# A change to a kernel

A Trainium2 kernel in raw Bass. Each change is traced through the code before it is run; then its result is given, and at the end why.

## The inputs

From the reference program:

~~~python
kernel_name = 'mk_adaln_attn_ffn_d1_seqx_r4_5d9666'
~~~

The reference program's inputs, by name, type and shape:

~~~text
x: float32 [32, 64, 512]
itok_B_0_7: int32 [32]
itok_B_1_198: int32 [32]
L0_cond_weights: float32 [8, 64, 64]
L0_attn_Wq: float32 [2048, 512]
L0_attn_bq: float32 [2048]
L0_attn_Wk: float32 [512, 512]
L0_attn_bk: float32 [512]
L0_attn_Wv: float32 [512, 512]
L0_attn_bv: float32 [512]
L0_attn_Wo: float32 [512, 2048]
L0_cond2_weights: float32 [200, 64, 64]
L0_ffn_Wr: float32 [16, 512]
L0_ffn_br: float32 [16]
L0_ffn_W1: float32 [2048, 512]
L0_ffn_W2: float32 [512, 2048]
~~~

## The kernel

This version passes the check below. Parts that the changes do not touch are left out, as marked.

~~~python
import concourse.bass as bass
from concourse import mybir
from contextlib import ExitStack
F32 = mybir.dt.float32
F16 = mybir.dt.float16
I32 = mybir.dt.int32
U32 = mybir.dt.uint32
ALU = mybir.AluOpType
ACT = mybir.ActivationFunctionType
AX = mybir.AxisListType
B, C, T = 32, 64, 512
H, KVH, D = 16, 4, 128
GQ = H // KVH
NB, TOPK = 16, 4
KC = T // 128
GB = 8
NG = B // GB
TOK = GB * C
NP = GB // 2
# ... lines 20 to 24 left out
SQ_, SA_, SF_ = H + NP, KVH * NP, NP + 6 * NP
A_CR = 8
GS = NG - 1
NT = GS * NP
NS = NT * TOPK + NB
# ... lines 30 to 37 left out
def adaln_attn_ffn(nc, x_d, i1_d, i2_d, cw_d, cw2_d, wq_d, wk_d, wv_d, wo_d, bq_d, bk_d, bv_d,
                   wr_d, br_d, w1_d, w2_d, x1_d, mask_d, out_d):
    ctx = ExitStack()
    with ctx:
# ... lines 42 to 45 left out
        def sem(name):
            return ctx.enter_context(nc.semaphore(name))
        wa = sb("wa", [128, 2, KC, H * D], F16)
        wb = sb("wb", [128, 2, H, T], F16)
        wk = sb("wk", [128, 2, KC, KVH * D], F16)
        wv = sb("wv", [128, 2, KC, KVH * D], F16)
        wr = sb("wr", [128, 2, KC, NB], F16)
        wr32 = sb("wr32", [128, KC, NB], F32)
        bq = sb("bq", [128, H], F32)
        bq1 = sb("bq1", [128, H], F32)
# ... lines 56 to 62 left out
        rows = sb("rows", [128, 2, 2 * T], F16)
        xin = sb("xin", [128, 2, T], F32)
        xs = sb("xs", [128, 2, 2, T], F16)
        cw = sb("cw", [128, 2, 128], F32)
        cws = sb("cws", [128, 2, 2, 128], F16)
        hT = sb("hT", [128, 2, KC, TOK], F16)
# ... lines 69 to 71 left out
        sk = sb("sk", [128, 2, 2, KVH * D], F16)
        vsb = sb("vs", [128, 4 * KVH * DV], F16)
        vs = vsb[:].rearrange("p (s a h d) -> p s a h d", s=2, a=2, h=KVH)
        kv = sb("kv", [128, 2, GB, KVH, DV], F16)
        e = sb("e", [128, 2, TOK], F32)
        u = sb("u", [128, 2, TOK], F32)
        sq = sb("sq", [128, 2, 2, GB, GQ // 2, C, 2], F16)
        att = sb("att", [128, 2, 4, 128], F32)
        att16 = sb("att16", [128, 2, 2, 4, 128], F16)
        den = sb("den", [128, 4], F32)
        rden = sb("rden", [128, 4], F32)
        mids = sb("mids", [128, 2 * H * TOK], F16)
        mid_a = mids[:].rearrange("p (q m n) -> p q m n", q=SA_, m=8)
        mid_h = mids[:].rearrange("p (q a t s h) -> p q a t s h", q=SA_, a=2, t=2, h=2)
        xres = sb("xres", [128, 2, T], F32)
        w2s = (kv[:].rearrange("p a b j d -> p (a b j d)")[:, 0:H * T].rearrange("p (h t) -> p h t", h=H),
               sq[:].rearrange("p s a b t c h -> p (s a b t c h)").rearrange("p (h t) -> p h t", h=H))
        w2flat = (kv[:].rearrange("p a b j d -> p (a b j d)"),
                  sq[:].rearrange("p s a b t c h -> p (s a b t c h)"))
        hT2 = sk[:].rearrange("p s a (k t) -> p s a k t", k=KC)
# ... lines 92 to 96 left out
        turned_rows = (kvf[:, 0, :].bitcast(F16), kvf[:, 1, :].bitcast(F16), rows[:, 0, :], rows[:, 1, :])
        slot = sb("slot", [128, NT, TOPK], U32)
        tri = sb("tri", [128, 128], F16)
        ones = sb("ones", [128, 128], F16)
        id16 = sb("id16", [128, 128], F16)
# ... lines 102 to 104 left out
        mask = sb("mask", [128, NP, NB], F16)
# ... lines 106 to 111 left out
        tabf = sb("tabf", [128, 1], F16)
        tab = wr32[0:1, :, :].rearrange("p k n -> p (k n)").bitcast(I32)
        eq = ku[:, 0:128].bitcast(F16).rearrange("p (t k n) -> p t k n", t=NP, k=TOPK)
# ... lines 115 to 117 left out
        lg = ku[:, 128:192].rearrange("p (t n) -> p t n", t=NP)
        top = ku[:, 192:224].rearrange("p (t k) -> p t k", t=NP)
        topi = ku[:, 224:256].bitcast(U32).rearrange("p (t k) -> p t k", t=NP)
        topf = ku[:, 256:288].rearrange("p (t k) -> p t k", t=NP)
        need4 = ku[:, 128:192].rearrange("p (t n) -> p t n", t=NP)
# ... lines 123 to 128 stand in the diff
        vsf = vsb[:, 0:2048].bitcast(F32).rearrange("p (s f) -> p s f", s=2)
        att16f = att16[:].rearrange("p s a t d -> p (s a t d)").bitcast(F32).rearrange("p (s f) -> p s f", s=2)
        x1k = (att[:, 0, :, :].rearrange("p t d -> p (t d)"), att[:, 1, :, :].rearrange("p t d -> p (t d)"),
               att16f[:, 0, :], att16f[:, 1, :])
        xT = tuple(r.rearrange("p (j t) -> p j t", j=8) for r in turned_rows) + tuple(mid_a[:, NP * c, :, :] for c in range(4))
        eg = e
        hs = u[:].rearrange("p s t -> p (s t)").bitcast(F16).rearrange("p (s a t) -> p s a t", s=2, a=2)
# ... lines 136 to 138 left out
        cb = ((midf[:, 1, :], midf[:, 2, :], midf[:, 3, :], midf[:, 5, :], midf[:, 6, :]),
              (midf[:, 7, :], midf[:, 9, :], midf[:, 10, :], midf[:, 11, :], midf[:, 13, :]),
              (midf[:, 14, :], midf[:, 15, :], xsf[:, 0, :], xsf[:, 1, :], xres[:, 0, :]))
        xg_d = nc.dram_tensor("xg_dram", [ROWS, 2 * T], F16, kind="Internal").ap()
# ... lines 143 to 171 left out
        sk_lo = sem("sk_lo")
        vs_hi = sem("vs_hi")
        vs_lo = sem("vs_lo")
# ... lines 175 to 177 left out
        q_free = [sem(f"q_free{i}") for i in range(2)]
        e_ready = sem("e_ready")
        e_hi = sem("e_hi")
        e_free = sem("e_free")
        heads_free = sem("heads_free")
# ... lines 183 to 190 stand in the diff
        pool_late = sem("pool_late")
        hT2_hi = sem("hT2_hi")
        hT2_lo = sem("hT2_lo")
        rows_in = [sem(f"rows_in{i}") for i in range(NP)]
# ... lines 195 to 201 left out
        scat = [sem(f"scat{i}") for i in range(NP)]
        tab_own = sem("tab_own")
        filled = sem("filled")
        state_set = sem("state_set")
# ... lines 206 to 251 left out
        UNITS += [(2, k, j) for j in range(KVH) for k in range(0, KC, 2)] + [(3, h, 0) for h in range(0, H, 2)]
        W_Q, W_O, W_ALL = 4, 12, 20
        S_1, S_ALL = 8, 16
# ... lines 255 to 266 left out
        def _(sp):
            for q in stored:
                sp.sem_inc(q, 16)
            sp.dma_start(idx[0:1, 0, :], i1_d.rearrange("(a n) -> a n", a=1)).then_inc(idx_in[0], 16)
            def load_x(layer, g, p):
                n = seq(layer, g, p)
                s = n % 2
                src, w_d, m = (x_d, cw_d, 8) if layer == 0 else (x1_d, cw2_d, 200)
                t = g * GB + 2 * p
                if n >= 2:
                    sp.wait_ge(x_lo, n - 1)
                if layer == 1 and g < GS:
                    sp.wait_ge(stored[s], 16 * (2 * g + p // 2 + 2))
                if layer == 0 or g < GS:
                    sp.dma_start(xin[:, s, :], src[t:t + 2, :, :].rearrange("b c t -> (b c) t")).then_inc(x_in[s], 16)
                if n == 0:
                    sp.wait_ge(idx_in[0], 16)
                    sp.wait_ge(pool_consts, 1)
                for h in range(1 if n < 2 else 2):
                    i = sp.value_load(idx[0:1, layer, t + h:t + h + 1], min_val=0, max_val=m - 1)
                    sp.dma_start(cw[64 * h:64 * h + 64, s, 64 * h:64 * h + 64],
                                 w_d[bass.ds(i, 1), :, :].rearrange("a c d -> (a c) d")).then_inc(x_in[s], 16)
            def load_res(g, p):
                s = p % 2
                t = g * GB + 2 * p
                if g == GS and p >= 2:
# ... lines 293 to 298 stand in the diff
                t = g * GB + 2 * p
                sp.wait_ge(q_free[s], (SQ_ // 2) * g + H // 2 + p // 2 + 2)
                sp.dma_start(x1_d[t:t + 2, :, :].rearrange("b c t -> (b c) t"), xres[:, s, :]).then_inc(stored[s], 16)
# ... lines 302 to 342 stand in the diff
                load_x(1, g, 0)
                load_res(g, 3)
                store(g, 2)
# ... lines 346 to 357 stand in the diff
                for t in range(4, NX):
                    load_slots(t)
                load_res(g, 3)
                load_x(1, g, 2)
                load_x(1, g, 3)
            def load_weights(q):
                w, rows_, cols = UNITS[2 * q]
                w_d = (wk_d, wv_d, wq_d, wo_d)[w]
                if q >= 4:
                    sp.wait_ge(w_lo, 2 * (q - 3))
                sp.dma_start(wstage[:, 4 * (q % 4):4 * (q % 4) + 4, :],
                             w_d[rows_ * 128:(rows_ + 4) * 128, cols * 512:(cols + 1) * 512]
                             .rearrange("(k p) n -> p k n", p=128)).then_inc(w_in[q % 4], 16)
            load_x(0, 0, 0)
            load_x(0, 0, 1)
            load_weights(1)
            for n, (b_sb, b_d) in enumerate(((bk1, bk_d), (bv, bv_d))):
                sp.dma_start(b_sb[:], b_d.rearrange("(a n) -> a n", a=1).to_broadcast([128, 512])).then_inc(bias_in, 16)
                load_x(0, 0, 2 + n)
            sp.dma_start(bq[:], bq_d).then_inc(consts_in, 16)
            sp.dma_start(brb[:], br_d.rearrange("(a n) -> a n", a=1).to_broadcast([128, NB])).then_inc(consts_in, 16)
            sp.dma_start(wr32[:], wr_d.rearrange("(k p) n -> p k n", p=128)).then_inc(consts_in, 16)
            for q in range(2, 10):
                load_weights(q)
            sp.dma_start(idx[0:1, 1, :], i2_d.rearrange("(a n) -> a n", a=1)).then_inc(idx_in[1], 16)
# ... lines 383 to 390 stand in the diff
                    sp.wait_ge(o_free, NP * GS + 2)
                elif t >= NX:
                    sp.wait_ge(w1_done, (t - NX) // 4 + 1)
                sp.dma_start_transpose(xT[t % NX], xg_d[128 * t:128 * t + 128, :]).then_inc(x_ld[t % NX], 16)
            def store_slots(t):
                if t % 2 == 0:
                    sp.wait_ge(y_act, t // 2 + 1)
                else:
                    sp.wait_ge(y_dve, t // 2 + 1)
                sp.dma_start(y_d[128 * t:128 * t + 128, :], yb[t % 4]).then_inc(y_st[t % 4], 16)
            def store_dense(p):
                sp.wait_ge(fin, p + 1)
                t = GS * GB + 2 * p
                sp.dma_start(out_d[t:t + 2, :, :].rearrange("b c t -> (b c) t"), x1k[p]).then_inc(fin_st, 16)
            first_body()
            for g in range(1, NG - 1):
                body(g)
            last_body(NG - 1)
# ... lines 409 to 417 left out
            sp.wait_ge(fin_st, 16 * NP)
            for c in range(NC):
                sp.wait_ge(out_st[c], 16 * (NT // NC))
        @block.gpsimd
        def _(pool):
# ... lines 423 to 429 left out
            def late_consts():
                pool.affine_select(out=id16[:], in_=ones[:], compare_op=ALU.is_equal, fill=0.0, base=0,
                                   pattern=[[1, 128]], channel_multiplier=-1).then_inc(pool_late, 1)
                pool.affine_select(out=tri[:], in_=ones[:], compare_op=ALU.is_gt, fill=0.0, base=0,
# ... lines 434 to 436 left out
                pool.affine_select(out=owner[:], in_=iota[:], compare_op=ALU.is_equal, fill=0.0, base=0,
                                   pattern=[[1, NB]], channel_multiplier=-1).then_inc(pool_late, 1)
            def x_split(layer, g, p):
# ... lines 440 to 442 left out
                pool.tensor_tensor(xs[:, s, 1, :], x1k[p] if (layer, g) == (1, GS) else xin[:, s, :], xs[:, s, 0, :], ALU.subtract)
                pool.tensor_tensor(cws[:, s, 1, :], cw[:, s, :], cws[:, s, 0, :], ALU.subtract).then_inc(x_lo, 1)
            def kv_split(g, p):
                s = p % 2
                pool.wait_ge(sk_hi, g * NP + p + 1)
                pool.tensor_tensor(sk[:, s, 1, :], kf, sk[:, s, 0, :], ALU.subtract).then_inc(sk_lo, 1)
                pool.wait_ge(vs_hi, g * NP + p + 1)
                pool.tensor_tensor(vs[:, s, 1, :, 0:D], vf.rearrange("p (h d) -> p h d", h=KVH),
                                   vs[:, s, 0, :, 0:D], ALU.subtract).then_inc(vs_lo, 1)
            def scatter(m):
                p = m % NP
                if m == 0:
                    pool.wait_ge(filled, 16 * NS)
                pool.wait_ge(placed, m // NP + 1)
                pool.wait_ge(rows_in[p], 16 * (m // NP + 1))
                for k in range(TOPK):
                    pool.indirect_dma_start(xg_d, bass.IndirectOffsetOnAxis(ap=slot[:, m, k:k + 1], axis=0),
                                            turned_rows[p], None).then_inc(scat[p], 16)
# ... lines 461 to 487 left out
            for p in range(NP):
                x_split(1, GS, p)
            def mask_rows():
# ... lines 491 to 493 left out
                pool.wait_ge(st_lo, S_ALL)
# ... lines 495 to 498 left out
            def gather(m):
# ... lines 500 to 502 left out
                if m == 0:
                    pool.wait_ge(o_free, NP * NG + 1)
                    pool.wait_ge(q_free[0], (SQ_ // 2) * NG + 1)
# ... lines 506 to 522 left out
        def _(act):
# ... lines 524 to 532 left out
            def constants():
# ... lines 534 to 536 left out
                nc.scalar.activation(wr[:, 0, :, :], wr32[:], ACT.Copy).then_inc(act_consts, 1)
            def x_high(layer, g, p):
                n = seq(layer, g, p)
                s = n % 2
                if (layer, g) == (1, GS):
                    act.wait_ge(x_in[s], 48 * ((seq(1, GS, 0) // 2)) + 32 * (p // 2 + 1))
                    act.wait_ge(q_free[s], (SQ_ // 2) * g + H // 2 + p // 2 + 2)
# ... lines 544 to 547 left out
                nc.scalar.activation(xs[:, s, 0, :], x1k[p] if (layer, g) == (1, GS) else xin[:, s, :], ACT.Copy)
                nc.scalar.activation(cws[:, s, 0, :], cw[:, s, :], ACT.Copy).then_inc(x_hi, 1)
            def cond_high(g, p):
                act.wait_ge(cond_done, seq(0, g, p) + 1)
                if g:
                    act.wait_ge(q_done, H * g)
                nc.scalar.activation(hT[:, 0, :, p * 128:(p + 1) * 128], F[p % 2][:].rearrange("p (k n) -> p k n", k=KC),
                                     ACT.Copy).then_inc(hT_hi, 1)
            def cond2_high(m):
                s = m % 2
                act.wait_ge(cond_done, seq(1, m // NP, m % NP) + 1)
                if m % NP >= 2:
                    act.wait_ge(routed, m - 1)
                    act.wait_ge(rows_in[m % NP - 2], 16 * (m // NP + 1))
                nc.scalar.activation(hT2[:, s, 0, :, :], F[0][:].rearrange("p (k n) -> p k n", k=KC),
                                     ACT.Copy).then_inc(hT2_hi, 1)
            def cond3_high(p):
# ... lines 565 to 582 stand in the diff
            def k_expo(g, p, f, order=STEADY):
                act.wait_ge(f_read, f + read(order, "k", p))
                if g or p:
                    act.wait_ge(sk_lo, g * NP + p)
                if g >= 2 and p == 0:
                    act.wait_ge(scat[0], 64 * (g - 1))
                nc.scalar.activation(kf, ku[:], ACT.Exp, bias=negone[:]).then_inc(k_exp, 1)
            def k_high(g, p):
# ... lines 591 to 594 left out
                if g >= 2 and p < 2:
                    act.wait_ge(routed, NP * (g - 1))
                    act.wait_ge(rows_in[2 + p], 16 * (g - 1))
                nc.scalar.activation(sk[:, s, 0, :], kf, ACT.Copy).then_inc(sk_hi, 1)
            def v_high(g, p, f, order=STEADY):
                s = p % 2
                act.wait_ge(f_read, f + read(order, "v", p))
                nc.scalar.activation(vs[:, s, 0, :, 0:D], vf.rearrange("p (h d) -> p h d", h=KVH),
                                     ACT.Copy).then_inc(vs_hi, 1)
            def kvprod_high(g, p, order=STEADY, n0=0, n1=4):
                for n in range(n0, n1):
                    jj, b = n // 2, n % 2
                    act.wait_ge(kv_done, 4 * (g * NP + p) + n + 1)
                    act.wait_ge(heads_free, SA_ * g + A_CR)
                    nc.scalar.activation(kv[:, 0, 2 * p + b, 2 * jj:2 * jj + 2, :],
                                         bank(order, ("kv", p, n))[0][:, 0:2 * DV].rearrange("p (j d) -> p j d", j=2), ACT.Copy).then_inc(kv_hi, 1)
            def q_read(g, h):
                s = h % 2
                act.wait_ge(q_done, H * g + h + 1)
                act.wait_ge(e_free, H * g + h + 1)
                nc.scalar.activation(e[:, s, :], Q[s][:], ACT.Exp, bias=bq[:, h:h + 1], scale=1.0 / WS)
                nc.scalar.activation(u[:, s, :], Q[s][:], ACT.Identity, bias=bq1[:, h:h + 1],
                                     scale=1.0 / WS).then_inc(q_free[s], 1)
            def q_high(g, h):
                act.wait_ge(e_ready, H * g + h + 1)
                act.wait_ge(heads_free, SA_ * g + 4 * (h // GQ) - 4 + A_CR)
# ... lines 621 to 637 stand in the diff
                b = v % 4
                if v >= 4:
                    act.wait_ge(st_lo, v - 3)
                elif b == 0:
                    act.wait_ge(k_done, NP * NG)
                elif b == 2:
                    act.wait_ge(v_done, NP * NG)
# ... lines 645 to 647 left out
            def late_high(v):
# ... lines 649 to 652 left out
                if v == 0:
                    act.wait_ge(q_done, H * NG)
                if v == S_1:
                    act.wait_ge(heads_free, SA_ * NG + A_CR)
                nc.scalar.activation(late_unit_at(v, 0), stages[b], ACT.Copy, scale=WS).then_inc(st_hi, 1)
            def wide_part(g):
# ... lines 659 to 662 left out
                for h in range(H):
                    q_read(g, h)
                    if h:
                        q_high(g, h - 1)
                    if g == 0 and h < W_ALL - W_O:
# ... lines 668 to 675 stand in the diff
                        if h in (14, 15):
                            x_high(0, g + 1, h - 12)
                    if g == 0:
                        continue
                    if h == 1:
                        cond2_high(m)
                    elif h == 2:
# ... lines 683 to 723 stand in the diff
                for p in (2, 3):
                    k_expo(g + 1, p, f)
                    k_high(g + 1, p)
                    v_high(g + 1, p, f)
                    kvprod_high(g + 1, p - 1)
                kvprod_high(g + 1, 3)
            def last_body(g):
                for v in range(4):
# ... lines 732 to 760 stand in the diff
                for v in range(v0, v1):
                    act.wait_ge(w_in[v // 2 % 4], 16 * (v // 8 + 1))
                    c = 2 * v % 16
                    nc.scalar.activation(unit_at(v, 0), wstage[:, c:c + 2, :], ACT.Copy, scale=WS).then_inc(w_hi, 1)
            x_high(0, 0, 0)
# ... lines 766 to 792 left out
            for g in range(NG - 1):
                body(g, (g + 1) * SF_)
            last_body(NG - 1)
            def gelu(q):
# ... lines 797 to 800 left out
                else:
                    act.wait_ge(e_free, H * NG + 2)
# ... lines 803 to 806 left out
                nc.scalar.activation(hs[:, s, 0, :], eg[:, s, :], ACT.Copy).then_inc(hs_hi, 1)
            def y_evict(q):
                for t in (4 * q, 4 * q + 2):
# ... lines 810 to 812 left out
                    nc.scalar.activation(yb[t % 4], YB[t % NY], ACT.Copy, scale=1.0 / WS).then_inc(y_act, 1)
            def dense_high(i):
                act.wait_ge(d_masked, i + 1)
                if i == 0:
                    act.wait_ge(o_free, NP * NG + 1)
                nc.scalar.activation(hd[:, 0, i, :], ed[:, i % 2, :], ACT.Copy).then_inc(d_hi, 1)
# ... lines 819 to 828 left out
            for q in range(NQ + 1):
# ... lines 830 to 835 left out
                if q == 1:
                    cond3_high(0)
                    x_high(1, GS, 2)
# ... lines 839 to 851 left out
        def _(dve):
            ctx.enter_context(nc.allow_low_precision(reason="whole numbers, exact in these types"))
            for q in q_free:
                dve.sem_inc(q, 1)
            dve.sem_inc(e_free, 2)
            dve.sem_inc(m_free, 2)
# ... lines 858 to 864 left out
            nc.vector.memset(rows[:, 0, :], 0.0).then_inc(state_set, 1)
# ... lines 866 to 869 left out
            nc.vector.memset(scan[:], 0.0).then_inc(state_set, 1)
# ... lines 871 to 874 left out
            def router_low():
                dve.wait_ge(act_consts, 2)
                nc.vector.tensor_tensor(wr[:, 1, :, :], wr32[:], wr[:, 0, :, :], ALU.subtract).then_inc(dve_consts, 1)
            def cond_low(g, p):
                dve.wait_ge(hT_hi, g * NP + p + 1)
                nc.vector.tensor_tensor(hT[:, 1, :, p * 128:(p + 1) * 128], F[p % 2][:].rearrange("p (k n) -> p k n", k=KC),
                                        hT[:, 0, :, p * 128:(p + 1) * 128], ALU.subtract).then_inc(f_read, 1)
            def cond2_low(m):
                s = m % 2
                dve.wait_ge(hT2_hi, m + 1)
                nc.vector.tensor_tensor(hT2[:, s, 1, :, :], F[0][:].rearrange("p (k n) -> p k n", k=KC),
                                        hT2[:, s, 0, :, :], ALU.subtract).then_inc(hT2_lo, 1)
            def cond3_low(p):
                dve.wait_ge(hT2_hi, NT + p + 1)
                nc.vector.tensor_tensor(hT[:, 1, :, p * 128:(p + 1) * 128], F[0][:].rearrange("p (k n) -> p k n", k=KC),
                                        hT[:, 0, :, p * 128:(p + 1) * 128], ALU.subtract).then_inc(hT2_lo, 1)
# ... lines 891 to 896 left out
            def v_bias(g, p):
                dve.wait_ge(v_done, g * NP + p + 1)
                if g or p:
                    dve.wait_ge(vs_lo, g * NP + p)
                if g >= 2 and p == 0:
                    dve.wait_ge(scat[1], 64 * (g - 1))
# ... lines 903 to 908 left out
            def kvprod_low(g, p, order=STEADY, n0=0, n1=4):
                for n in range(n0, n1):
                    jj, b = n // 2, n % 2
                    dve.wait_ge(kv_hi, 4 * (g * NP + p) + n + 1)
                    nc.vector.tensor_tensor(kv[:, 1, 2 * p + b, 2 * jj:2 * jj + 2, :],
                                            bank(order, ("kv", p, n))[0][:, 0:2 * DV].rearrange("p (j d) -> p j d", j=2),
                                            kv[:, 0, 2 * p + b, 2 * jj:2 * jj + 2, :], ALU.subtract).then_inc(f_read, 1)
            def q_max(g, h):
                s = h % 2
                dve.wait_ge(q_free[s], (SQ_ // 2) * g + h // 2 + 2)
                nc.vector.scalar_tensor_tensor(out=e[:, s, :], in0=e[:, s, :], scalar=1.0, in1=u[:, s, :],
                                               op0=ALU.min, op1=ALU.max).then_inc(e_ready, 1)
            def q_low(g, h):
                dve.wait_ge(e_hi, H * g + h + 1)
                nc.vector.tensor_tensor(sq[:, (h // GQ) % 2, 1, :, h % GQ // 2, :, h % 2],
                                        e[:, h % 2, :].rearrange("p (b s) -> p b s", b=GB),
                                        sq[:, (h // GQ) % 2, 0, :, h % GQ // 2, :, h % 2], ALU.subtract).then_inc(e_free, 1)
            def normalise(g, n):
                at = 2 * SA_ * g
                dve.wait_ge(heads_free, SA_ * g + n + 1 + A_CR)
                Mq = M[n % 2]
                nc.vector.tensor_scalar(den[:].rearrange("p (a b) -> p a b", a=2), Mq[:, :, D:2 * DV:DV], EPS, 1.0 / AS,
                                        ALU.add, ALU.mult).then_inc(nrm_own, 1)
                dve.wait_ge(nrm_own, at + 2 * n + 1)
                nc.vector.reciprocal(rden[:], den[:]).then_inc(nrm_own, 1)
                dve.wait_ge(nrm_own, at + 2 * n + 2)
                nc.vector.tensor_tensor(att[:, n % 2, :, :].rearrange("p (b a) d -> p a b d", a=2),
                                        Mq[:, :, 0:2 * DV].rearrange("p a (b d) -> p a b d", b=2)[:, :, :, 0:D],
                                        rden[:].rearrange("p (a b) -> p a b", a=2).unsqueeze(3).to_broadcast([128, 2, 2, D]),
                                        ALU.mult).then_inc(m_free, 1)
# ... lines 939 to 953 stand in the diff
            def route(gg):
                at = R_OWN * gg
                dve.wait_ge(routed, NP * (gg + 1))
                dve.wait_ge(k_elu, NP * min(gg + 2, NG))
                if gg:
                    dve.wait_ge(placed, min(gg, GS))
                logits = F[1 if gg < GS else 0]
# ... lines 961 to 965 left out
                nc.vector.tensor_tensor(lg, lg, mx[:].unsqueeze(2).to_broadcast([128, NP, NB]), ALU.subtract).then_inc(rt_own, 1)
# ... lines 967 to 985 left out
            def position(gg):
# ... lines 987 to 1013 left out
                nc.vector.tensor_tensor(first1, pgs, need, ALU.subtract).then_inc(po_own, 1)
                nc.vector.tensor_tensor(last_page[:], last_page[:], upto[:, NB - 1:NB], ALU.add).then_inc(po_own, 1)
                dve.wait_ge(po_own, at + 12)
                nc.vector.scalar_tensor_tensor(out=jump, in0=first1, scalar=128.0, in1=caps[:, 0, :],
                                               op0=ALU.mult, op1=ALU.subtract).then_inc(po_own, 1)
# ... lines 1019 to 1021 left out
                nc.vector.tensor_tensor(delta, jump, off[:], ALU.subtract).then_inc(po_own, 1)
# ... lines 1023 to 1042 left out
            def page_blocks():
                dve.wait_ge(po_own, P_OWN * GS)
                nc.vector.tensor_reduce(tabf[0:NS, :], owner[0:NS, :], AX.X, ALU.add).then_inc(tab_own, 1)
            def table():
                dve.wait_ge(tab_ps, 1)
                nc.vector.tensor_copy(tab, F[1][0:1, 256:256 + NS]).then_inc(tab_sb, 1)
            def late_low(v):
                dve.wait_ge(st_hi, v + 1)
                nc.vector.scalar_tensor_tensor(out=late_unit_at(v, 1), in0=stages[v % 4], scalar=WS,
                                               in1=late_unit_at(v, 0), op0=ALU.mult, op1=ALU.subtract).then_inc(st_lo, 1)
            def wide_part(g):
                m = NP * (g - 1)
                for h in range(H):
# ... lines 1056 to 1060 left out
                    if h >= 5:
                        normalise(g, h - 5)
                    if h >= 6:
                        att_low(g, h - 6)
# ... lines 1065 to 1068 left out
                    elif h in (4, 5):
                        cond2_low(m + h - 2)
                    elif h == 7:
                        route(g - 1)
                    elif h == 10:
                        position(g - 1)
                        if g == GS:
                            page_blocks()
                    elif h == 14 and g == GS:
                        table()
                q_low(g, H - 1)
            def body(g):
                wide_part(g)
                cond_low(g + 1, 0)
                cond_low(g + 1, 1)
                att_low(g, 10)
                normalise(g, 11)
                att_low(g, 11)
                normalise(g, 12)
                cond_low(g + 1, 2)
                att_low(g, 12)
                normalise(g, 13)
                cond_low(g + 1, 3)
                k_bias(g + 1, 0)
                att_low(g, 13)
                normalise(g, 14)
                k_max(g + 1, 0)
                v_bias(g + 1, 0)
                att_low(g, 14)
                normalise(g, 15)
                k_bias(g + 1, 1)
                att_low(g, 15)
                k_max(g + 1, 1)
                add_res(g, 0)
                v_bias(g + 1, 1)
                kvprod_low(g + 1, 0)
                add_res(g, 1)
                for p in (2, 3):
                    k_bias(g + 1, p)
                    k_max(g + 1, p)
                    v_bias(g + 1, p)
                    kvprod_low(g + 1, p - 1)
                    if p == 2:
                        add_res(g, p)
                kvprod_low(g + 1, 3)
                add_res(g, 3)
            def last_body(g):
                wide_part(g)
# ... lines 1117 to 1138 stand in the diff
                for v in range(12, S_ALL):
                    late_low(v)
                add_res(g, 1)
            def weight_low(v0, v1):
                for v in range(v0, v1):
                    dve.wait_ge(w_hi, v + 1)
                    c = 2 * v % 16
                    nc.vector.scalar_tensor_tensor(out=unit_at(v, 1), in0=wstage[:, c:c + 2, :], scalar=WS,
                                                   in1=unit_at(v, 0), op0=ALU.mult, op1=ALU.subtract).then_inc(w_lo, 1)
# ... lines 1148 to 1173 left out
            dve.wait_ge(state_set, 2)
            for g in range(NG - 1):
                body(g)
            last_body(NG - 1)
            def gelu_low(q):
                s = q % 2
                dve.wait_ge(hs_hi, q + 1)
                nc.vector.tensor_tensor(hs[:, s, 1, :], eg[:, s, :], hs[:, s, 0, :], ALU.subtract).then_inc(hs_lo, 1)
# ... lines 1182 to 1187 left out
            def dense_low(i):
                dve.wait_ge(d_hi, i + 1)
                nc.vector.tensor_tensor(hd[:, 1, i, :], ed[:, i % 2, :], hd[:, 0, i, :], ALU.subtract).then_inc(d_lo, 1)
# ... lines 1191 to 1241 left out
        def _(pe):
            pe.sem_inc(heads_free, A_CR)
            pe.sem_inc(o_free, 1)
# ... lines 1245 to 1249 left out
            def cond(g, p, f, order=STEADY):
# ... lines 1251 to 1253 left out
                if order is STEADY:
                    pe.wait_ge(f_read, f + p - 1)
                    if g >= 2:
                        pe.wait_ge((hT2_lo, placed)[s], (NP * (g - 1), g - 1)[s])
# ... lines 1258 to 1263 left out
            def cond2(m):
# ... lines 1265 to 1268 left out
                if p == 0 and g < GS:
                    pe.wait_ge(f_read, SF_ * (g + 2))
                elif p:
                    pe.wait_ge(hT2_lo, m)
# ... lines 1273 to 1276 left out
            def router(m):
                s, p = m % 2, m % NP
                pe.wait_ge(hT2_lo, m + 1)
                for k in range(KC):
                    last = product(F[1][:, p * NB:(p + 1) * NB], lambda a: hT2[:, s, a, k, :], lambda b: wr[:, b, k, :], k, KC)
                last.then_inc(routed, 1)
            def dense_router():
                pe.wait_ge(hT2_lo, NT + NP)
# ... lines 1285 to 1289 left out
            def turn_mask():
                pe.wait_ge(masked, GS + 1)
# ... lines 1292 to 1313 left out
            def kv_product(g, p, n, f, order=STEADY):
                s, jj, b = p % 2, n // 2, n % 2
                if n == 0:
                    pe.wait_ge(sk_lo, g * NP + p + 1)
                    pe.wait_ge(vs_lo, g * NP + p + 1)
# ... lines 1319 to 1327 left out
            def wide(g, h):
                pe.wait_ge(q_free[h % 2], (SQ_ // 2) * g + h // 2 + 1)
# ... lines 1330 to 1334 left out
            def heads(g, n):
                j, i = n // NP, n % NP
                pe.wait_ge(e_free, H * g + GQ * j + GQ - 1 + 3)
                pe.wait_ge(m_free, SA_ * g + n + 1)
# ... lines 1339 to 1342 left out
                                       lambda c: kv[:, c, 2 * i + b, j, :], 0, 1)
                last.then_inc(heads_free, 1)
            def output(g, p, c):
                if c == 0:
                    pe.wait_ge(q_free[p % 2], (SQ_ // 2) * g + H // 2 + p // 2 + 1)
# ... lines 1348 to 1354 stand in the diff
                if c == 3:
                    last.then_inc(o_free, 1)
            BETWEEN = {(0, n): (1, n + 1) for n in range(3)}
            BETWEEN.update({(1, n): (2, n) for n in range(4)})
            BETWEEN.update({(2, 0): (3, 0), (2, 1): (3, 1), (2, 3): (3, 2), (3, 1): (3, 3)})
            def wide_part(g, f):
                m = NP * (g - 1)
                for h in range(H):
# ... lines 1363 to 1367 left out
                    if h in (13, 14) and g < NG - 1:
# ... lines 1369 to 1373 left out
                    elif h == 2:
                        cond2(m + 1)
                        router(m)
                    elif h == 3:
                        router(m + 1)
                    elif h == 4:
                        cond2(m + 2)
                    elif h == 5:
                        cond2(m + 3)
                        router(m + 2)
                    elif h == 6:
                        router(m + 3)
                    elif h == 9:
                        count(g - 1)
                    elif h == 12 and g == GS:
                        turn_table()
            def turn_table():
                pe.wait_ge(tab_own, 1)
                nc.tensor.matmul(F[1][0:1, 256:256 + NS], tabf[0:NS, :], id16[0:NS, 0:NS],
                                 start=True, stop=True).then_inc(tab_ps, 1)
            def body(g, f):
                wide_part(g, f)
                output(g, 0, 0)
                heads(g, 11)
                output(g, 0, 1)
                heads(g, 12)
                cond(g + 1, 2, f)
                output(g, 0, 2)
                heads(g, 13)
                cond(g + 1, 3, f)
                output(g, 1, 0)
                project(g + 1, 0, 0, f)
                heads(g, 14)
                project(g + 1, 0, 1, f)
                heads(g, 15)
                project(g + 1, 1, 0, f)
                output(g, 0, 3)
                project(g + 1, 1, 1, f)
                for p in range(NP):
                    if 0 < p < 3:
                        project(g + 1, p + 1, 0, f)
                        project(g + 1, p + 1, 1, f)
                    for n in range(4):
                        kv_product(g + 1, p, n, f)
                        if (p, n) in BETWEEN:
                            output(g, *BETWEEN[p, n])
# ... lines 1420 to 1463 left out
            def first_layer(q):
                s = q % 2
                if q == 0:
                    pe.wait_ge(m_free, SA_ * NG + 2)
# ... lines 1468 to 1478 left out
            def second_layer(q):
                s = q % 2
                pe.wait_ge(hs_lo, q + 1)
                if q == 0:
                    pe.wait_ge(st_lo, S_ALL)
# ... lines 1484 to 1492 left out
            def dense_first(i):
                if i < 2:
                    pe.wait_ge(q_free[i], (SQ_ // 2) * NG + 1)
# ... lines 1496 to 1565 left out
~~~

## The check

Each version is built for the chip and then run in the instruction-level simulator with its race detector on. The run must end, and the outputs must be finite and agree with the reference within bounds. A version can fail by a data race, a semaphore race, a deadlock, NaN or inf, wrong values, a read of memory that it has not written, or a refusal by the build. The simulator fills memory that was never written with NaN and refuses most reads of bytes that still belong to an earlier tile.

## Change 1, to the kernel above

~~~diff
--- before.py
+++ after.py
@@ -123,6 +123,8 @@
         pgs, first1, jump, claim1, claim, delta, grow = (ku[:, 192 + 16 * i:208 + 16 * i] for i in range(7))
         shift = ku[:, 304:368].rearrange("p (t n) -> p t n", t=NP)
         maskT = ku[0:NB, 128:384].bitcast(F16)
+        att16s = (att16[:, 0, :, :, :], att16[:, 1, :, :, :],
+                  xres[:, 1, :].bitcast(F16).rearrange("p (a t d) -> p a t d", a=2, t=4))
         midf = mids[:].bitcast(F32).rearrange("p (n f) -> p n f", n=SA_)
         xsf = xs[:].rearrange("p s a t -> p (s a t)").bitcast(F32).rearrange("p (s f) -> p s f", s=2)
         skf = sk[:].rearrange("p s a t -> p (s a t)").bitcast(F32).rearrange("p (s f) -> p s f", s=2)
@@ -183,8 +185,7 @@
         m_free = sem("m_free")
         att_hi = sem("att_hi")
         att_lo = sem("att_lo")
-        turns = sem("turns")
-        turned = [sem(f"turned{i}") for i in range(2)]
+        turned = [sem(f"turned{i}") for i in range(3)]
         o_free = sem("o_free")
         res_in = [sem(f"res_in{i}") for i in range(2)]
         stored = [sem(f"stored{i}") for i in range(2)]
@@ -293,6 +294,8 @@
                     sp.wait_ge(q_free[s], (SQ_ // 2) * g + H // 2 + 2)
                 else:
                     sp.wait_ge(stored[s], 16 * (2 * g + p // 2 + 1))
+                if p == 1:
+                    sp.wait_ge(turned[2], 16 * ((SA_ * g + SA_) // 3))
                 sp.dma_start(xres[:, s, :], x_d[t:t + 2, :, :].rearrange("b c t -> (b c) t")).then_inc(res_in[s], 16)
             def store(g, p):
                 s = p % 2
@@ -302,41 +305,76 @@
             def fill(i0, i1):
                 for i in range(i0, i1):
                     sp.dma_start(xg_d.rearrange("(p r) c -> p r c", p=128)[:, i, :], rows[:, 0, :]).then_inc(filled, 16)
+            def turn(g, n):
+                m = SA_ * g + n
+                sp.wait_ge(att_lo, m + 1)
+                if n == 0:
+                    sp.wait_ge(o_free, NP * g + 1)
+                sp.dma_start_transpose(mid_a[:, n, :, :], att16s[m % 3].rearrange("p a t d -> p (a t d)"))\
+                    .then_inc(turned[m % 3], 16)
+            def turn_rows(m):
+                s, p = m % 2, m % NP
+                sp.wait_ge(hT2_lo, m + 1)
+                if p < 2:
+                    sp.wait_ge(sk_lo, NP * (m // NP + 2))
+                    sp.wait_ge(vs_lo, NP * (m // NP + 2))
+                elif m < NP:
+                    sp.wait_ge(filled, 16 * NS)
+                else:
+                    sp.wait_ge(scat[p], 64 * (m // NP))
+                sp.dma_start_transpose(turned_rows[p].rearrange("p (j t) -> p j t", j=8),
+                                       hT2[:, s, :, :, :].rearrange("p a k t -> p (a k t)")).then_inc(rows_in[p], 16)
             def first_body():
                 load_x(0, 1, 0)
                 load_x(0, 1, 1)
                 load_res(0, 0)
+                sp.wait_ge(state_set, 1)
+                for h in range(7):
+                    sp.wait_ge(q_free[h % 2], h // 2 + 2)
+                    fill(3 * h, 3 * h + 3)
+                for n in range(13):
+                    turn(0, n)
+                    fill(21 + 2 * n, 23 + 2 * n)
+                    if n == 3:
+                        load_x(0, 1, 2)
+                    if n == 4:
+                        load_x(0, 1, 3)
+                for n in range(13, 16):
+                    turn(0, n)
                 load_res(0, 1)
-                sp.wait_ge(state_set, 1)
-                for h in range(H):
-                    sp.wait_ge(q_free[h % 2], h // 2 + 2)
-                    fill(2 * h, 2 * h + 2)
-                    if h == 11:
-                        load_x(0, 1, 2)
-                    if h == 12:
-                        load_x(0, 1, 3)
-                for n in range(11, 16):
-                    sp.wait_ge(m_free, n + 3)
-                    fill(2 * n + 10, 2 * n + 12)
+                fill(47, 52)
                 store(0, 0)
-                fill(42, 48)
                 load_res(0, 2)
+                fill(52, 56)
                 store(0, 1)
-                fill(48, 54)
                 load_x(1, 0, 0)
                 load_res(0, 3)
+                fill(56, 60)
                 store(0, 2)
-                fill(54, 60)
                 load_x(1, 0, 1)
+                fill(60, 64)
                 store(0, 3)
-                fill(60, 64)
-            def body(g):
+            def rows_part(g):
                 load_x(1, g - 1, 2)
                 load_x(1, g - 1, 3)
                 load_res(g, 0)
+                turn_rows(NP * g - 4)
+                turn_rows(NP * g - 3)
+                if g < GS:
+                    load_x(0, g + 1, 0)
+                turn_rows(NP * g - 2)
+                if g < GS:
+                    load_x(0, g + 1, 1)
+                turn_rows(NP * g - 1)
+            def body(g):
+                rows_part(g)
+                for n in range(16):
+                    turn(g, n)
+                    if n == 3:
+                        load_x(0, g + 1, 2)
+                    if n == 4:
+                        load_x(0, g + 1, 3)
                 load_res(g, 1)
-                for p in range(NP):
-                    load_x(0, g + 1, p)
                 store(g, 0)
                 load_res(g, 2)
                 store(g, 1)
@@ -346,12 +384,14 @@
                 load_x(1, g, 1)
                 store(g, 3)
             def last_body(g):
-                load_x(1, g - 1, 2)
-                load_x(1, g - 1, 3)
-                load_res(g, 0)
+                rows_part(g)
+                for n in range(16):
+                    turn(g, n)
+                    if n == 3:
+                        load_x(1, g, 0)
+                    if n == 4:
+                        load_x(1, g, 1)
                 load_res(g, 1)
-                load_x(1, g, 0)
-                load_x(1, g, 1)
                 for t in range(4):
                     load_slots(t)
                 load_res(g, 2)
@@ -383,8 +423,6 @@
             sp.wait_ge(idx_in[1], 16)
             def load_slots(t):
                 if t == 0:
-                    for q in turned:
-                        sp.wait_ge(q, 16 * (SA_ // 2) * NG)
                     for q in scat:
                         sp.wait_ge(q, 64 * GS)
                 elif t == 4:
@@ -565,18 +603,6 @@
                 act.wait_ge(cond_done, seq(1, GS, p) + 1)
                 nc.scalar.activation(hT[:, 0, :, p * 128:(p + 1) * 128], F[0][:].rearrange("p (k n) -> p k n", k=KC),
                                      ACT.Copy).then_inc(hT2_hi, 1)
-            def turn_rows(m):
-                s, p = m % 2, m % NP
-                act.wait_ge(hT2_lo, m + 1)
-                if p < 2:
-                    act.wait_ge(sk_lo, NP * (m // NP + 2))
-                    act.wait_ge(vs_lo, NP * (m // NP + 2))
-                elif m < NP:
-                    act.wait_ge(filled, 16 * NS)
-                else:
-                    act.wait_ge(scat[p], 64 * (m // NP))
-                act.dma_start_transpose(turned_rows[p].rearrange("p (j t) -> p j t", j=8),
-                                        hT2[:, s, :, :, :].rearrange("p a k t -> p (a k t)")).then_inc(rows_in[p], 16)
             def mask_high():
                 act.wait_ge(maskT_ps, 1)
                 nc.scalar.activation(maskT, F[0][0:NB, :], ACT.Copy).then_inc(maskT_sb, 1)
@@ -621,17 +647,13 @@
                 nc.scalar.activation(sq[:, (h // GQ) % 2, 0, :, h % GQ // 2, :, h % 2],
                                      e[:, h % 2, :].rearrange("p (b s) -> p b s", b=GB), ACT.Copy).then_inc(e_hi, 1)
             def att_high(g, n):
-                s = n % 2
-                act.wait_ge(m_free, SA_ * g + n + 3)
-                if g or n >= 2:
-                    act.wait_ge(turned[s], 16 * SA_ // 2 * g + 16 * (n // 2))
-                nc.scalar.activation(att16[:, s, 0, :, :], att[:, s, :, :], ACT.Copy).then_inc(att_hi, 1)
-            def turn(g, n):
-                act.wait_ge(att_lo, SA_ * g + n + 1)
-                act.wait_ge(o_free, NP * g + 1)
-                act.sem_inc(turns, 1)
-                act.dma_start_transpose(mid_a[:, n, :, :], att16[:, n % 2, :, :, :].rearrange("p a t d -> p (a t d)"))\
-                    .then_inc(turned[n % 2], 16)
+                s, m = n % 2, SA_ * g + n
+                act.wait_ge(m_free, m + 3)
+                if m >= 3:
+                    act.wait_ge(turned[m % 3], 16 * (m // 3))
+                if g and m % 3 == 2 and n < 3:
+                    act.wait_ge(stored[1], 32 * g + 16)
+                nc.scalar.activation(att16s[m % 3][:, 0, :, :], att[:, s, :, :], ACT.Copy).then_inc(att_hi, 1)
             def fetch(v):
                 if v >= S_ALL:
                     return
@@ -668,8 +690,6 @@
                         weight_high(W_O + h, W_O + h + 1)
                     if h >= 6:
                         att_high(g, h - 6)
-                    if h >= 7:
-                        turn(g, h - 7)
                     if g < NG - 1:
                         if h in (8, 9):
                             x_high(0, g + 1, h - 8)
@@ -683,41 +703,26 @@
                         cond2_high(m + 1)
                         x_high(1, g - 1, 2)
                     elif h == 3:
-                        turn_rows(m)
                         x_high(1, g - 1, 3)
-                    elif h == 4:
-                        turn_rows(m + 1)
-                        cond2_high(m + 2)
-                    elif h == 5:
-                        cond2_high(m + 3)
-                    elif h == 6:
-                        turn_rows(m + 2)
-                    elif h == 7:
-                        turn_rows(m + 3)
+                    elif h in (4, 5):
+                        cond2_high(m + h - 2)
                 q_high(g, H - 1)
-                turn(g, 9)
             def body(g, f):
                 wide_part(g)
                 cond_high(g + 1, 0)
                 cond_high(g + 1, 1)
                 att_high(g, 10)
-                turn(g, 10)
                 att_high(g, 11)
                 cond_high(g + 1, 2)
-                turn(g, 11)
                 att_high(g, 12)
                 cond_high(g + 1, 3)
-                turn(g, 12)
                 att_high(g, 13)
                 k_expo(g + 1, 0, f)
                 att_high(g, 14)
-                turn(g, 13)
                 k_high(g + 1, 0)
                 v_high(g + 1, 0, f)
                 att_high(g, 15)
-                turn(g, 14)
                 k_expo(g + 1, 1, f)
-                turn(g, 15)
                 k_high(g + 1, 1)
                 v_high(g + 1, 1, f)
                 kvprod_high(g + 1, 0)
@@ -732,29 +737,23 @@
                     fetch(v)
                 wide_part(g)
                 att_high(g, 10)
-                turn(g, 10)
                 late_high(0)
+                att_high(g, 11)
                 late_high(1)
-                att_high(g, 11)
-                turn(g, 11)
+                att_high(g, 12)
                 late_high(2)
                 late_high(3)
-                att_high(g, 12)
-                turn(g, 12)
+                att_high(g, 13)
                 late_high(4)
+                att_high(g, 14)
                 late_high(5)
-                att_high(g, 13)
-                turn(g, 13)
+                att_high(g, 15)
                 late_high(6)
-                att_high(g, 14)
-                turn(g, 14)
                 late_high(7)
-                att_high(g, 15)
-                turn(g, 15)
-                for v in range(8, 13):
+                for v in range(8, 12):
                     late_high(v)
                 x_high(1, g, 0)
-                for v in range(13, S_ALL):
+                for v in range(12, S_ALL):
                     late_high(v)
                 x_high(1, g, 1)
             def weight_high(v0, v1):
@@ -939,15 +938,15 @@
             def att_low(g, n):
                 s = n % 2
                 dve.wait_ge(att_hi, SA_ * g + n + 1)
-                nc.vector.tensor_tensor(att16[:, s, 1, :, :], att[:, s, :, :], att16[:, s, 0, :, :],
-                                        ALU.subtract).then_inc(att_lo, 1)
+                a16 = att16s[(SA_ * g + n) % 3]
+                nc.vector.tensor_tensor(a16[:, 1, :, :], att[:, s, :, :], a16[:, 0, :, :], ALU.subtract).then_inc(att_lo, 1)
             def add_res(g, p):
                 s = p % 2
                 dve.wait_ge(o_free, NP * g + p + 2)
                 dve.wait_ge(res_in[s], 16 * (2 * g + p // 2 + 1))
                 if g == GS and p == 2:
-                    for q in turned:
-                        dve.wait_ge(q, 16 * (SA_ // 2) * NG)
+                    for i, q in enumerate(turned):
+                        dve.wait_ge(q, 16 * ((SA_ * NG + 2 - i) // 3))
                 nc.vector.scalar_tensor_tensor(out=x1k[p] if g == GS else xres[:, s, :], in0=Q[s][:],
                                                scalar=1.0 / (WS * AS), in1=xres[:, s, :],
                                                op0=ALU.mult, op1=ALU.add).then_inc(q_free[s], 1)
@@ -1117,22 +1116,22 @@
                 att_low(g, 10)
                 normalise(g, 11)
                 late_low(0)
-                late_low(1)
                 att_low(g, 11)
                 normalise(g, 12)
+                late_low(1)
+                att_low(g, 12)
+                normalise(g, 13)
                 late_low(2)
                 late_low(3)
-                att_low(g, 12)
-                normalise(g, 13)
-                late_low(4)
-                late_low(5)
                 att_low(g, 13)
                 normalise(g, 14)
-                late_low(6)
+                late_low(4)
                 att_low(g, 14)
                 normalise(g, 15)
+                late_low(5)
+                att_low(g, 15)
+                late_low(6)
                 late_low(7)
-                att_low(g, 15)
                 for v in range(8, 12):
                     late_low(v)
                 add_res(g, 0)
@@ -1348,7 +1347,7 @@
                 if g == 0:
                     pe.wait_ge(w_lo, W_O + 2 * (c + 1))
                 n = NP * c + p
-                pe.wait_ge(turned[n % 2], 16 * (SA_ // 2) * g + 16 * (n // 2 + 1))
+                pe.wait_ge(turned[(SA_ * g + n) % 3], 16 * ((SA_ * g + n) // 3 + 1))
                 for h in range(4 * c, 4 * c + 4):
                     last = product(Q[p % 2][:], lambda a: mid_h[:, NP * c + p, a, h % GQ // 2, :, h % 2],
                                    lambda b: wb[:, b, h, :], h, H)
~~~

### Trace

1. Inventory in diff order.
- `att16s`: slots 0 and 1 are `att16`, slot 2 is `xres[:, 1, :]` as F16.
- `turns` is dropped and `turned` grows to three semaphores.
- `load_res` with p == 1 gains a wait on `turned[2]`.
- SP gains `turn` and `turn_rows`. `first_body`, `rows_part`, `body` and `last_body` are reordered, fills included.
- `load_slots(0)` loses its waits on `turned`.
- ACT loses both transposes. `att_high` gets slot m % 3 and new waits. ACT's tail is reordered.
- DVE: `att_low` slot, the final `turned` counts in `add_res`, tail order of `late_low`.
- PE: the `turned` wait in `output`.

2. Shape of slot 2. `xres[:, 1, :]` holds 512 F32, which is 1024 F16 = 2·4·128. It starts a multiple of 32 bytes into its tile. The Trainium skill asks a DMA transpose for a 2-byte type, a partition count that is a multiple of 16, an SBUF destination and HWDGE. F16, 128, `mids` and SP meet all four, and `turned_rows` is SBUF too. No allocation grows.

3. Reuse of the three slots. Here SA_ = 16, NG = 4 and m = 16g + n. `att_high` at m = 3 waits `turned[0]` ≥ 16, which is turn 0. At m = 20 it waits `turned[2]` ≥ 96: m = 2, 5, 8, 11, 14, 17 make six. At m = 63 it waits `turned[0]` ≥ 336, the 21 turns 0..60. PE at m = 63 waits 16·22, including its own. Can two turns on one semaphore be in flight together? Turn m follows `att_lo` m+1, which follows `att_hi`, which follows the full completion of turn m-3. So one at a time, and neither intermediate counts nor foreign increments can satisfy a wait.

4. Does slot 2 collide with the residual? Entering group g ≥ 1, exactly one n < 3 has m % 3 == 2: n = 1 for g = 1 (17), n = 0 for g = 2 (32), n = 2 for g = 3 (50). That call waits `stored[1]` ≥ 32g+16. The semaphore starts at 16 and gains 16 for p = 1 and p = 3 in each group before the last, so the value means `store(g-1, 3)` has landed. That store follows `add_res` through `q_free[1]`. For g = 0 nothing earlier lives there, since `load_res(0, 1)` now follows the turns.

5. Opposite direction: `load_res(g, 1)` waits `turned[2]` ≥ 16·((16g+16)//3), giving 5, 10, 16, 21 turns. Residue-2 indices below 16, 32, 48, 64 number 5 (last 14), 10 (29), 16 (47), 21 (62). Each count covers the final reader exactly. `load_res(g, 3)` comes after the p = 1 store, or in the last group after the `q_free` from `add_res(g, 1)`.

6. Final waits in `add_res(GS, 2)`: i = 0 gives 66//3 = 22, i = 1 gives 65//3 = 21, i = 2 gives 64//3 = 21, summing to 64. `x1k[2]` and `x1k[3]` lie in `att16`, whose readers are then done. `x1k[0]` and `x1k[1]` lie in `att`; `att_low(g, 15)` waited for `att_hi`, so ACT's reads are done before `add_res(g, 0)`, also in the new tail.

7. Writes into `mids`. `turn` waits `o_free` ≥ 4g+1 only for n == 0, but later turns sit behind it on SP, so every output of the previous group has read. `load_slots` for t = 4..7 writes pages 0, 4, 8, 12 after `o_free` ≥ 4·GS+2, hence after output p = 0 of the last group, which itself waited for those turns. Slots t < 4 write `turned_rows`, guarded by `scat` ≥ 64·GS. What did the removed `turned` wait protect? Transposes from two queues. The Trainium skill says transposes on different streams corrupt each other and defines a stream by issuer; all printed transposes now come from SP.

8. Transposed rows. `turn_rows` keeps its waits: `hT2_lo`, then `sk_lo`/`vs_lo`, `filled` or `scat`. Did ACT's order protect `sk`? `cond2_high` for m%4 ≥ 2 waits `rows_in`, and `k_high` with g ≥ 2, p < 2 waits `rows_in[2+p]`. So both overwrites wait for the DMA itself. `kf` and `vf` are protected by `scat[0]` and `scat[1]`.

9. Fills. Seven steps of 3 cover 0..20; thirteen steps of 2 cover 21..46; then 47..51, 52..55, 56..59, 60..63. NS = 12·4+16 = 64, so `filled` reaches 1024, with all fills issued before `turn_rows(2)` in group 1.

10. Cycle through SP, middle trip g = 1. SP runs load_x(1,0,2), load_x(1,0,3), load_res, turn_rows 0 and 1, load_x(0,2,0), turn_rows 2, load_x(0,2,1), turn_rows 3, turns. `load_x(0,2,0)` needs the split of (1,0,2), whose `x_high` is at h = 2. `turn_rows(2)` needs ACT/DVE h = 4, where `cond2_high(2)` needs `rows_in[0]`, issued earlier. After turn 3, `load_x(0,2,2)` needs the split of (0,2,0), whose `x_high` is at h = 8. ACT first blocks on turn 4 through `att_high(7)` at h = 13. Pool's exact body order is left out; even a `scatter` ahead of that split needs only `placed`, from DVE h = 10, plus `rows_in` and `filled`. No cycle appears.

11. Tail of SP. After turn 15 come `load_res(g, 1)` and `store(g, 0)`; `add_res(g, 1)` is the first consumer of the load. `att_high(15)` waits turn 12, which SP issues without needing any store of its group. In the last group the `load_x(1, 3, 0)` and `(1, 3, 1)` waits name splits of (1,2,2) and (1,2,3), from h = 2 and 3.

12. ACT and DVE in the last group. The interior of `late_high` is partly left out; `fetch(v)` waits `st_lo` ≥ v-3. Taking the tight case that `late_high(v)` needs `late_low(v-1)`: 1 needs low 0, before `att_low(11)`; 2 needs low 1, behind `normalise(12)` with `att_high(11)` already issued; 4 needs low 3, before `att_low(13)`; 5 needs low 4 behind `normalise(14)`; 6 needs low 5 behind `normalise(15)`; 7 needs low 6 behind `att_low(15)`, after `att_high(15)`. `x_high(1, g, 0)` needs `add_res(g, 0)`, after low 11. The queues advance.

13. `turns` had an increment in the printed code and no printed waiter; any user in left-out lines cannot be judged. The riskiest new access is ACT's write into `xres[:, 1, :]`, closed by `act.wait_ge(stored[1], 32 * g + 16)` one way and by `sp.wait_ge(turned[2], 16 * ((SA_ * g + SA_) // 3))` the other. The forecast is a pass, with residual risk in the unseen Pool order and late fetches.

Verdict before the run: it passes the check (chance of passing: 83 in 100).

### Result

The version passed the check.

## Why change 1 passed

A near version failed with a semaphore race:

~~~text
SemaphoreRace: SP (I-270) increments semaphore 147:turned0 from 16 to 32 and is not ordered after Activation (I-2432)'s wait for it >= 16, which can be met by SP (I-262) (incremented it to 16) and also by this update: on hardware the wait may pass after either.
~~~

From that version to this one:

~~~diff
--- before.py
+++ after.py
@@ -186,5 +186,5 @@
         att_hi = sem("att_hi")
         att_lo = sem("att_lo")
-        turned = [sem(f"turned{i}") for i in range(2)]
+        turned = [sem(f"turned{i}") for i in range(3)]
         o_free = sem("o_free")
         res_in = [sem(f"res_in{i}") for i in range(2)]
@@ -296,6 +296,5 @@
                     sp.wait_ge(stored[s], 16 * (2 * g + p // 2 + 1))
                 if p == 1:
-                    n = max(n for n in range(SA_) if (SA_ * g + n) % 3 == 2)
-                    sp.wait_ge(turned[n % 2], 16 * (SA_ // 2) * g + 16 * (n // 2 + 1))
+                    sp.wait_ge(turned[2], 16 * ((SA_ * g + SA_) // 3))
                 sp.dma_start(xres[:, s, :], x_d[t:t + 2, :, :].rearrange("b c t -> (b c) t")).then_inc(res_in[s], 16)
             def store(g, p):
@@ -313,5 +312,5 @@
                     sp.wait_ge(o_free, NP * g + 1)
                 sp.dma_start_transpose(mid_a[:, n, :, :], att16s[m % 3].rearrange("p a t d -> p (a t d)"))\
-                    .then_inc(turned[n % 2], 16)
+                    .then_inc(turned[m % 3], 16)
             def turn_rows(m):
                 s, p = m % 2, m % NP
@@ -652,5 +651,5 @@
                 act.wait_ge(m_free, m + 3)
                 if m >= 3:
-                    act.wait_ge(turned[(m - 3) % 2], 16 * ((m - 3) // 2 + 1))
+                    act.wait_ge(turned[m % 3], 16 * (m // 3))
                 if g and m % 3 == 2 and n < 3:
                     act.wait_ge(stored[1], 32 * g + 16)
@@ -947,6 +946,6 @@
                 dve.wait_ge(res_in[s], 16 * (2 * g + p // 2 + 1))
                 if g == GS and p == 2:
-                    for q in turned:
-                        dve.wait_ge(q, 16 * (SA_ // 2) * NG)
+                    for i, q in enumerate(turned):
+                        dve.wait_ge(q, 16 * ((SA_ * NG + 2 - i) // 3))
                 nc.vector.scalar_tensor_tensor(out=x1k[p] if g == GS else xres[:, s, :], in0=Q[s][:],
                                                scalar=1.0 / (WS * AS), in1=xres[:, s, :],
@@ -1349,5 +1348,5 @@
                     pe.wait_ge(w_lo, W_O + 2 * (c + 1))
                 n = NP * c + p
-                pe.wait_ge(turned[n % 2], 16 * (SA_ // 2) * g + 16 * (n // 2 + 1))
+                pe.wait_ge(turned[(SA_ * g + n) % 3], 16 * ((SA_ * g + n) // 3 + 1))
                 for h in range(4 * c, 4 * c + 4):
                     last = product(Q[p % 2][:], lambda a: mid_h[:, NP * c + p, a, h % GQ // 2, :, h % 2],
~~~

With three att16 slots, `turn(g, n)` waits only for `att_lo` (and for `o_free` at n == 0), so up to three transposes can be in flight. The break would come where two of them share a semaphore. The line that prevents it is `.then_inc(turned[m % 3], 16)`, with `act.wait_ge(turned[m % 3], 16 * (m // 3))`. Turn 3 needs `att_lo` 4, which needs `att_hi` 4, and that `att_high` has already waited for turn 0. Each semaphore therefore has at most one transpose outstanding.

The near version kept `turned[n % 2]` beside the three slots. Turns 0 and 2 both raised `turned0`, and nothing ordered turn 2 after turn 0 landed. `att_high` for m = 3 waited for 16. The message names Activation's wait >= 16, an SP increment to 16 and another SP increment from 16 to 32. These are likely that wait, turn 0 and turn 2.

The deciding rule is in the message: a wait must not be satisfiable by a second, unordered update. The Trainium skill (DMA page) gives the chip side: HWDGE increments arrive in parts, so two DMAs in flight on one semaphore can fill a count before the earlier one has landed. Slot 0 could then be overwritten while turn 0 still reads it (not run).

The trace in hindsight. The forecast was right. Step 3 decided it: each transpose is ordered after the completion of the one three earlier, on the same semaphore. Steps 4 to 6 recount correctly: `stored[1]` at 32g+16, then 5, 10, 16, 21 turns, and 22 + 21 + 21 = 64.

Step 10 is right that ACT's first wait for turn 4 is `att_high(7)` at h = 13, but it leaves out the earlier waits. In group 1 the first wait for a turn of that group is `att_high(3)` at h = 9, on turn 0. That wait closes too, because `load_x(0, 2, 1)` ahead of turn 0 needs the `x_high` at h = 3, `turn_rows(3)` the `cond2_high` at h = 5, and turn 0 itself the `att_high` at h = 6.

Steps 10 to 12 rest partly on unseen Pool order, `seq` and the body of `late_high`, and step 13 on unseen users of `turns`. The pass settles those doubts for the simulator only.

To carry over. When a DMA staging buffer goes from two slots to three, index the completion semaphores by the same slot number as the buffer. Then check that each DMA is ordered after the previous one on its semaphore has completed, or after the waits that count only up to that previous one, and recount every wait per residue.
